# A change to a kernel

A Trainium2 kernel in raw Bass. Each change is traced through the code before it is run; then its result is given, and at the end why.

## The inputs

From the reference program:

~~~python
kernel_name = 'mk_conv_preact_d1_conv_nchw64_r2_faa51e'
_drawn_inputs = setup_inputs
def setup_inputs(seed: int=0):
    np.random.seed(seed)
    _w = jnp.asarray
    def _rec_inputs():
        import jax
        import jax.numpy as jnp
        _gk = jax.random.key(seed)
        x = 7.22e-05 + 1 * jax.random.normal(jax.random.fold_in(_gk, 1), (32, 32, 32, 32), jnp.float32)
        return x
    x = _rec_inputs()
    def _L0_conv_setup():
        import jax, jax.numpy as jnp
        import numpy as np
        PS = 8
        E = 8
        def patchify(x, ps):
            B, C, h, w = x.shape
            nv, nh = (h // ps, w // ps)
            xp = jnp.pad(x, ((0, 0), (0, 0), (1, 1), (1, 1)))
            k = ps + 2
            iv = jnp.arange(nv)[:, None] * ps + jnp.arange(k)[None, :]
            ih = jnp.arange(nh)[:, None] * ps + jnp.arange(k)[None, :]
            win = xp[:, :, iv[:, None, :, None], ih[None, :, None, :]]
            return win.reshape(B * nv * nh, C, k, k)
        def unpatchify(y, h, w, ps):
            y = y[:, :, 1:-1, 1:-1]
            nv, nh = (h // ps, w // ps)
            C = y.shape[1]
            p = y.reshape(-1, C, nv * nh, ps * ps)
            B = p.shape[0]
            p = p.transpose(0, 1, 3, 2)
            p = p.reshape(B, C, ps, ps, nv, nh)
            p = p.transpose(0, 1, 4, 2, 5, 3)
            return p.reshape(B, C, h, w)
        key = jax.random.key(seed)
        k1, k2, k3 = jax.random.split(key, 3)
        C = 32
        x = jax.random.normal(k1, (32, C, 32, 32), dtype=jnp.float32)
        Wg = jax.random.normal(k2, (C, E), dtype=jnp.float32) * 0.05
        bg = jnp.zeros((E,), dtype=jnp.float32)
        Wexp = jax.random.normal(k3, (E, C, C, 3, 3), dtype=jnp.float32) * 0.05
        bexp = jnp.zeros((E, C), dtype=jnp.float32)
        return {'x': x, 'Wg': Wg, 'bg': bg, 'Wexp': Wexp, 'bexp': bexp}
    _L0_conv_all = _L0_conv_setup()
    _L0_conv_in = {k: v for k, v in _L0_conv_all.items() if k in ('Wg', 'bg', 'Wexp', 'bexp')}
    del _L0_conv_all
    return {'x': x, 'L0_conv_Wg': _L0_conv_in['Wg'], 'L0_conv_bg': _L0_conv_in['bg'], 'L0_conv_Wexp': _L0_conv_in['Wexp'], 'L0_conv_bexp': _L0_conv_in['bexp']}
def setup_inputs(seed=0):
    import zlib
    import numpy as np
    out = dict(_drawn_inputs(seed))
    spreads = {'L0_conv_bg': (0.0, 0.1), 'L0_conv_bexp': (0.0, 0.8)}
    factors = {}
    for name, (base, spread) in spreads.items():
        noise = np.random.default_rng([zlib.crc32(name.encode()), seed]).standard_normal(out[name].shape)
        drawn = base * np.exp(spread * noise) if base else spread * noise
        out[name] = jnp.asarray(drawn.astype(out[name].dtype))
    for name, factor in factors.items():
        out[name] = (out[name] * factor).astype(out[name].dtype)
    return out
~~~

## The kernel

This version passes the check below.

~~~python
from contextlib import ExitStack
import concourse.bass as bass
from concourse import mybir
B, C, H, W = 32, 32, 32, 32
E, TAPS, PS = 8, 3, 8
NB = 5
NP = NB * NB
GI, GROUPS = 4, B // 4
GN = GI * NP
PIX = PS * PS
WIN = PS + 2
PITCH = NB * PS + 2
KROWS = PS * WIN
KC = TAPS * C + 1
NW = TAPS * C
WG = C // 16
PARTS = 3
LOT, LOTS = NB, NP // NB
CH = 5
CHUNKS = [(t, min(CH, NW - t)) for t in range(0, NW, CH)]
WARM_UP = 10
C_ID, C_OWN, C_PATCH, C_CODE, C_END = 0, 128, 256, 256 + NP, 384 + NP
ROUTING_AT = {0: "turn", 1: "logits", 6: "select"}
def group_order(has_next):
    chunks = [("chunk", c) for c in range(len(CHUNKS))] if has_next else []
    order = []
    for n in range(NP):
        order.append(("conv", n))
        if has_next and n in ROUTING_AT:
            order.append((ROUTING_AT[n],))
        if n > max(ROUTING_AT) and len(chunks) > 3:
            order.append(chunks.pop(0))
        if n >= LOT and n % LOT == 3:
            order.append(("blocks", n // LOT - 1))
    order.append(("blocks", LOTS - 1))
    order += chunks
    return order + [("channels", 0), ("channels", 1)]
def build(nc, x, wg, bg, wexp, bexp, consts, out):
    fp32, bf16 = mybir.dt.float32, mybir.dt.bfloat16
    ALU, ACT, AX = mybir.AluOpType, mybir.ActivationFunctionType, mybir.AxisListType
    with ExitStack() as ctx:
        def sb(name, shape, dt=fp32):
            return ctx.enter_context(nc.sbuf_tensor(name, shape, dt))
        def bank(name, banks=1):
            return ctx.enter_context(nc.psum_tensor(name, [128, 512 * banks], fp32))
        def sem(name):
            return ctx.enter_context(nc.semaphore(name))
        XG = [sb(f"XG{u}", [128, GN, KROWS]) for u in range(2)]
        WS = [sb(f"WS{u}", [128, GN, NW]) for u in range(2)]
        XR = [sb(f"XR{u}", [128, GI, 256]) for u in range(2)]
        XN = sb("XN", [128, PITCH * PITCH])
        WIND = sb("WIND", [128, NP * WIN * WIN])
        Y = sb("Y", [PIX, GI, NP * C])
        Z = [sb(f"Z{i}", [128, LOT, PIX]) for i in range(2)]
        KEPT = sb("KEPT", [64, GI, 4, C * 4])
        WP = sb("WP", [128, C, TAPS, KC], bf16)
        BT = sb("BT", [128, WG])
        CONST = sb("CONST", [128, C_END])
        IDB = sb("IDB", [128, 128], bf16)
        WGT = sb("WGT", [C, E])
        BG = sb("BG", [128, E])
        STATS = sb("STATS", [128, GROUPS, 12])
        MV = sb("MV", [128, GROUPS, 2])
        VAR, ROOT, RSTD, NEWT = (sb(n, [128, GROUPS]) for n in ("VAR", "ROOT", "RSTD", "NEWT"))
        SUMS = sb("SUMS", [128, NP])
        FEAT = [sb(f"FEAT{u}", [128, C]) for u in range(2)]
        FEATT = sb("FEATT", [C, GN])
        LOGIT, LMINUS, LEXP, LCODE = (sb(n, [128, E]) for n in ("LOGIT", "LMINUS", "LEXP", "LCODE"))
        LMAX, LSUM, LPICK, PROB = (sb(n, [128, 1]) for n in ("LMAX", "LSUM", "LPICK", "PROB"))
        HOT = sb("HOT", [128, 128], bf16)
        PSEL = sb("PSEL", [128, NP])
        HOTT = sb("HOTT", [128, GN], bf16)
        PB = [sb(f"PB{u}", [128, NP]) for u in range(2)]
        XALL = WS[1][:].rearrange("p n w -> p (n w)")[:, 0:GROUPS * H * W].rearrange("p (g f) -> p g f", g=GROUPS)
        XC = WIND[:, 0:H * W]
        ident = CONST[:, C_ID:C_ID + 128]
        WROW = WG * TAPS * KC
        spare = XG[1][:].rearrange("p n k -> p (n k)")
        WR = spare[:, 0:WG * C * 9]
        W0 = spare[:, 1024:1024 + WROW]
        WPART = spare[:, 2048:2048 + PARTS * WROW // 2].bitcast(bf16).rearrange("p (t f) -> p t f", t=PARTS)
        conv_bank = [bank(f"conv_bank{i}") for i in range(2)]
        chunk_bank = [bank(f"chunk_bank{i}") for i in range(2)]
        channels_bank = [bank(f"channels_bank{i}") for i in range(2)]
        blocks_bank = bank("blocks_bank", 2)
        parts_dram = nc.dram_tensor("weight_parts", (PARTS, 128, WROW), bf16).ap()
        windows_dram = [nc.dram_tensor(f"windows{u}", (GI * C * NP, WIN * WIN), fp32).ap() for u in range(2)]
        sums_dram = [nc.dram_tensor(f"sums{u}", (GI * C, NP), fp32).ap() for u in range(2)]
        x_loaded = [sem(f"x_loaded{g}") for g in range(GROUPS)]
        xc_loaded = sem("xc_loaded")
        w_loaded, bias_loaded, small_loaded = sem("w_loaded"), sem("bias_loaded"), sem("small_loaded")
        parts_split, parts_written, wp_loaded = sem("parts_split"), sem("parts_written"), sem("wp_loaded")
        pads_set = sem("pads_set")
        chain = sem("chain")
        var_ready, root_ready, normalised = sem("var_ready"), sem("root_ready"), sem("normalised")
        windows_ready, windows_written = sem("windows_ready"), sem("windows_written")
        sums_ready, sums_written, feat_loaded = sem("sums_ready"), sem("sums_written"), sem("feat_loaded")
        xg_loaded = [sem(f"xg_loaded{u}") for u in range(2)]
        residual_loaded = [sem(f"residual_loaded{u}") for u in range(2)]
        turned, feat_ready, logits_done = sem("turned"), sem("feat_ready"), sem("logits_done")
        centred, exp_done = sem("centred"), sem("exp_done")
        onehot_ready, select_done, select_copied = sem("onehot_ready"), sem("select_done"), sem("select_copied")
        chunk_done, chunk_copied = sem("chunk_done"), sem("chunk_copied")
        conv_done, z_ready = sem("conv_done"), sem("z_ready")
        blocks_done, blocks_copied = sem("blocks_done"), sem("blocks_copied")
        pool_go, pe_go, kept_ready = sem("pool_go"), sem("pe_go"), sem("kept_ready")
        channels_done, out_ready, out_stored = sem("channels_done"), sem("out_ready"), sem("out_stored")
        NCH = len(CHUNKS)
        x_rows = x.rearrange("(g b) c h w -> g (b c) (h w)", b=GI)
        x_rows_all = x.rearrange("b c h w -> (b c) (h w)")
        x_quarters = x.rearrange("b c (v r) w -> (c v) b (r w)", v=4)
        out_quarters = out.rearrange("b c (v r) w -> (c v) b (r w)", v=4)
        block = ctx.enter_context(nc.Block())
        @block.sync
        def _(sp):
            sp.dma_start(XALL[:, 0, :], x_rows[0]).then_inc(x_loaded[0], 16)
            sp.dma_start(WR, wexp.rearrange("e (g c) i h w -> (e g) (c i h w)", c=WG)).then_inc(w_loaded, 16)
            sp.dma_start(BT[:], bexp.rearrange("e (g c) -> (e g) c", c=WG)).then_inc(bias_loaded, 16)
            def write_windows(g, u):
                sp.wait_ge(windows_ready, g + 1)
                sp.dma_start(windows_dram[u].rearrange("(p k) w -> p (k w)", k=NP), WIND[:]
                             ).then_inc(windows_written, 16)
            def read_patches(u):
                for ky in range(TAPS):
                    sp.dma_start(XG[u][ky * C:(ky + 1) * C],
                                 windows_dram[u].rearrange("(n j) w -> j n w", j=C)[:, :, ky * WIN:ky * WIN + KROWS]
                                 ).then_inc(xg_loaded[u], 16)
            def quarters(g, u):
                sp.dma_start(XR[u][:], x_quarters[:, bass.ds(g * GI, GI), :]).then_inc(residual_loaded[u], 16)
            sp.wait_ge(pads_set, 3)
            write_windows(0, 0)
            sp.wait_ge(windows_written, 16)
            read_patches(0)
            for g in range(1, GROUPS):
                sp.dma_start(XALL[:, g, :], x_rows[g]).then_inc(x_loaded[g], 16)
            sp.wait_ge(parts_split, 1)
            sp.dma_start(parts_dram.rearrange("t p f -> p t f"), WPART).then_inc(parts_written, 16)
            sp.wait_ge(parts_written, 16)
            sp.wait_ge(pads_set, 4)
            sp.dma_start(WP[0:PARTS * E].rearrange("p c k m -> p (c k m)"),
                         parts_dram.rearrange("t (e g) f -> (t e) (g f)", g=16)).then_inc(wp_loaded, 16)
            quarters(0, 0)
            write_windows(1, 1)
            sp.wait_ge(pads_set, 5)
            def group(g, u, has_next, has_second, i):
                if has_next:
                    sp.wait_ge(windows_written, g * 16 + 32)
                if has_second:
                    sp.dma_start(XC, x_rows_all[bass.ds((g + 2) * GI * C, GI * C), :]).then_inc(xc_loaded, 16)
                if has_next:
                    read_patches(1 - u)
                    sp.wait_ge(out_stored, g * 32 + 16)
                    quarters(g + 1, 1 - u)
                if has_second:
                    write_windows(g + 2, u)
                for q in range(2):
                    sp.wait_ge(out_ready, g * 2 + q + 1)
                    sp.dma_start(out_quarters[:, bass.ds(g * GI + 2 * q, 2), :],
                                 XR[u][:, 2 * q:2 * q + 2, :]).then_inc(out_stored, 16)
            sp.sem_inc(out_stored, 16)
            with sp.Fori(0, 3) as i:
                for u in range(2):
                    group(i * 2 + u, u, True, True, i)
            group(6, 0, True, False, 3)
            group(7, 1, False, False, 3)
            sp.wait_ge(out_stored, 16 + 32 * GROUPS)
        @block.gpsimd
        def _(pool):
            pool.dma_start(CONST[:], consts).then_inc(small_loaded, 16)
            pool.dma_start(WGT[:], wg).then_inc(small_loaded, 16)
            pool.dma_start(BG[:], bass.AP(bg.tensor, 0, [[0, 128], [1, E]])).then_inc(small_loaded, 16)
            regions = [(XN[:], 0.0), (HOT[:], 0.0), (XG[0][TAPS * C:KC], 1.0), (WP[:], 0.0)]
            for n, (region, value) in enumerate(regions):
                nc.gpsimd.memset(region, value).then_inc(pads_set, 1)
                pool.wait_ge(pads_set, n + 1)
            def features(g, u):
                pool.wait_ge(sums_ready, g + 1)
                pool.sem_inc(pool_go, 1)
                pool.dma_start(sums_dram[u], SUMS[:]).then_inc(sums_written, 16)
                pool.wait_ge(sums_written, g * 16 + 16)
                pool.sem_inc(pool_go, 1)
                pool.dma_start(FEAT[u][0:GN], sums_dram[u].rearrange("p k -> (p k)").rearrange("(n j) -> n j", j=C)
                               ).then_inc(feat_loaded, 16)
            def crop(g):
                done = 0
                for lot in range(LOTS):
                    pool.wait_ge(blocks_copied, g * LOTS + lot + 1)
                    pool.sem_inc(pool_go, 1)
                    whole = (lot + 1) * LOT * C // NP
                    for b in range(GI):
                        kept = nc.gpsimd.tensor_copy(
                            bass.AP(KEPT, b * 16 * C + done * 4, [[GI * 16 * C, PIX], [4 * C, 4], [1, 4 * (whole - done)]]
                                    ).rearrange("p h (c v) -> p h c v", v=4),
                            bass.AP(Y, b * NP * C + done * NP,
                                    [[GI * NP * C, PIX], [1, 4], [NP, whole - done], [NB, 4]]))
                        if lot == LOTS - 1:
                            kept.then_inc(kept_ready, 1)
                    done = whole
            features(0, 0)
            features(1, 1)
            pool.wait_ge(parts_written, 16)
            nc.gpsimd.memset(XG[1][TAPS * C:KC], 1.0).then_inc(pads_set, 1)
            with pool.Fori(0, (GROUPS - 2) // 2) as i:
                for u in range(2):
                    pool.wait_ge(feat_loaded, (i * 2 + u) * 16 + 32)
                    pool.sem_inc(pool_go, 1)
                    features(i * 2 + u + 2, u)
                    crop(i * 2 + u)
            crop(GROUPS - 2)
            crop(GROUPS - 1)
        @block.vector
        def _(dve):
            steps = [0]
            def then_next(ins):
                steps[0] += 1
                ins.then_inc(chain, 1)
                dve.wait_ge(chain, steps[0])
            def restart_chain():
                dve.sem_clear(chain)
                steps[0] = 0
            def statistics(first, end, turn):
                for g in range(first, end):
                    dve.wait_ge(x_loaded[g], 16)
                    for h in range(2):
                        last = nc.vector.bn_stats(STATS[:, g, 6 * h:6 * h + 6], XALL[:, g, 512 * h:512 * (h + 1)])
                then_next(last)
                for g in range(first, end):
                    last = nc.vector.bn_aggr(MV[:, g, :], STATS[:, g, :])
                then_next(last)
                r, t, v = (a[:, first:end] for a in (RSTD, NEWT, VAR))
                nc.vector.tensor_scalar(v, MV[:, first:end, 1], 1e-5, None, ALU.add).then_inc(var_ready, 1)
                dve.wait_ge(root_ready, turn)
                then_next(nc.vector.reciprocal(r, ROOT[:, first:end]))
                then_next(nc.vector.tensor_tensor(t, r, r, ALU.mult))
                then_next(nc.vector.tensor_tensor(t, t, v, ALU.mult))
                then_next(nc.vector.tensor_scalar(t, t, -0.5, 1.5, ALU.mult, ALU.add))
                then_next(nc.vector.tensor_tensor(r, r, t, ALU.mult))
            def normalise(g, rows):
                inside = bass.AP(XN, PITCH + 1, [[PITCH * PITCH, 128], [PITCH, H], [1, W]])
                nc.vector.tensor_scalar(inside, rows.rearrange("p (h w) -> p h w", w=W),
                                        MV[:, bass.ds(g, 1), 0], RSTD[:, bass.ds(g, 1)],
                                        ALU.subtract, ALU.mult).then_inc(normalised, 1)
                dve.wait_ge(normalised, g + 1)
            def windows(g, first, end):
                size = NB * WIN * WIN
                for vi in range(first, end):
                    last = nc.vector.tensor_copy(
                        WIND[:, vi * size:(vi + 1) * size].rearrange("p (h r s) -> p h r s", h=NB, r=WIN),
                        bass.AP(XN, vi * PS * PITCH, [[PITCH * PITCH, 128], [PS, NB], [PITCH, WIN], [1, WIN]]))
                if end == NB:
                    last.then_inc(windows_ready, 1)
            def sums(g):
                dve.wait_ge(windows_ready, g + 1)
                if not isinstance(g, int) or g:
                    dve.wait_ge(sums_written, g * 16)
                nc.vector.tensor_reduce(SUMS[:], WIND[:].rearrange("p (k w) -> p k w", k=NP),
                                        AX.X, ALU.add).then_inc(sums_ready, 1)
            def split_weights():
                then_next(nc.vector.memset(W0, 0.0))
                dve.wait_ge(w_loaded, 16)
                raw = WR.rearrange("p (c i k x) -> p c k i x", c=WG, i=C, k=TAPS)
                w0 = W0.rearrange("p (c x m) -> p c x m", c=WG, x=TAPS)
                for kx in range(TAPS):
                    nc.vector.tensor_copy(w0[:, :, kx, 0:TAPS * C].rearrange("p c (k i) -> p c k i", k=TAPS),
                                          raw[:, :, :, :, kx])
                dve.wait_ge(bias_loaded, 16)
                then_next(nc.vector.tensor_copy(w0[:, :, 0, TAPS * C], BT[:]))
                then_next(nc.vector.tensor_copy(WPART[:, 0, :], W0))
                then_next(nc.vector.tensor_tensor(W0, W0, WPART[:, 0, :], ALU.subtract))
                then_next(nc.vector.tensor_copy(WPART[:, 1, :], W0))
                then_next(nc.vector.tensor_tensor(W0, W0, WPART[:, 1, :], ALU.subtract))
                nc.vector.tensor_copy(WPART[:, 2, :], W0).then_inc(parts_split, 1)
            def turn(g):
                dve.wait_ge(turned, g + 1)
                nc.vector.tensor_copy(FEATT[:], chunk_bank[0][0:C, 0:GN]).then_inc(feat_ready, 1)
            def routing(g):
                dve.wait_ge(logits_done, g + 1)
                then_next(nc.vector.scalar_tensor_tensor(LOGIT[0:GN], chunk_bank[0][0:GN, 128:128 + E],
                                                         1.0 / (WIN * WIN), BG[0:GN], ALU.mult, ALU.add))
                then_next(nc.vector.tensor_reduce(LMAX[0:GN], LOGIT[0:GN], AX.X, ALU.max))
                nc.vector.tensor_scalar(LMINUS[0:GN], LOGIT[0:GN], LMAX[0:GN], None,
                                        ALU.subtract).then_inc(centred, 1)
                dve.wait_ge(centred, g + 1)
                then_next(nc.vector.scalar_tensor_tensor(LCODE[0:GN], LMINUS[0:GN], 0.0,
                                                         CONST[0:GN, C_CODE:C_CODE + E], ALU.is_ge, ALU.mult))
                then_next(nc.vector.tensor_reduce(LPICK[0:GN], LCODE[0:GN], AX.X, ALU.min))
                nc.vector.tensor_scalar(HOT[0:GN], CONST[0:GN, C_CODE:C_CODE + 128], LPICK[0:GN], None, ALU.is_equal)
                dve.wait_ge(exp_done, g + 1)
                then_next(nc.vector.reciprocal(PROB[0:GN], LSUM[0:GN]))
                nc.vector.tensor_scalar(PSEL[0:GN], CONST[0:GN, C_PATCH:C_PATCH + NP], PROB[0:GN], None,
                                        ALU.mult).then_inc(onehot_ready, 1)
            def selection(g, u):
                dve.wait_ge(select_done, g + 1)
                nc.vector.tensor_copy(HOTT[:], chunk_bank[1][:, 0:GN])
                nc.vector.tensor_copy(PB[u][:], chunk_bank[1][:, 128:128 + NP]).then_inc(select_copied, 1)
            def weigh(g, u, lot):
                dve.wait_ge(conv_done, g * LOTS + lot + 1)
                prob = bass.AP(PB[u], lot * LOT, [[NP, 128], [1, LOT], [0, PIX]])
                nc.vector.scalar_tensor_tensor(Z[lot % 2][:],
                                               conv_bank[lot % 2][:, 0:LOT * PIX].rearrange("p (n s) -> p n s", s=PIX),
                                               0.0, prob, ALU.max, ALU.mult).then_inc(z_ready, 1)
            def residual(g, u, q, i):
                dve.wait_ge(residual_loaded[u], 16 * (i + 1))
                dve.wait_ge(channels_done, g * 2 + q + 1)
                cells = XR[u][:, 2 * q:2 * q + 2, :].rearrange("p b (r h s) -> p (b r) h s", h=4, s=PS)
                blocks = channels_bank[q][:].rearrange("p (h r s) -> p r h s", h=4, s=PS)
                nc.vector.tensor_tensor(cells, blocks, cells, ALU.add).then_inc(out_ready, 1)
            statistics(0, 1, 1)
            dve.wait_ge(pads_set, 2)
            normalise(0, XALL[:, 0, :])
            windows(0, 0, NB)
            sums(0)
            split_weights()
            dve.wait_ge(small_loaded, 16 * 3)
            nc.vector.tensor_copy(IDB[:], ident)
            turn(0)
            routing(0)
            selection(0, 0)
            statistics(1, GROUPS, 2)
            dve.wait_ge(windows_written, 16)
            normalise(1, XALL[:, 1, :])
            windows(1, 0, NB)
            sums(1)
            restart_chain()
            def group(g, u, has_next, has_second, i):
                if has_next:
                    turn(g + 1)
                    routing(g + 1)
                weigh(g, u, 0)
                if has_next:
                    selection(g + 1, 1 - u)
                if has_second:
                    dve.wait_ge(xc_loaded, g * 16 + 16)
                    normalise(g + 2, XC)
                weigh(g, u, 1)
                if has_second:
                    windows(g + 2, 0, NB)
                weigh(g, u, 2)
                if has_second:
                    sums(g + 2)
                for lot in range(3, LOTS):
                    weigh(g, u, lot)
                for q in range(2):
                    residual(g, u, q, i)
                restart_chain()
            with dve.Fori(0, 3) as i:
                for u in range(2):
                    group(i * 2 + u, u, True, True, i)
            group(6, 0, True, False, 3)
            group(7, 1, False, False, 3)
        @block.scalar
        def _(act):
            act.wait_ge(var_ready, 1)
            nc.scalar.activation(ROOT[:, 0:1], VAR[:, 0:1], ACT.Sqrt).then_inc(root_ready, 1)
            def exponent(g):
                act.wait_ge(centred, g + 1)
                nc.scalar.activation(LEXP[0:GN], LMINUS[0:GN], ACT.Exp, accum_out=LSUM[0:GN]).then_inc(exp_done, 1)
            def chunk(g, u, c):
                t, n = CHUNKS[c]
                act.wait_ge(chunk_done, g * NCH + c + 1)
                nc.scalar.copy(bass.AP(WS[u], t, [[GN * NW, KC], [1, n], [NW, GN]]),
                               chunk_bank[c % 2][0:KC, 0:n * GN].rearrange("p (t n) -> p t n", n=GN)
                               ).then_inc(chunk_copied, 1)
            def blocks(g, lot):
                act.wait_ge(blocks_done, g * LOTS + lot + 1)
                nc.scalar.copy(Y[:, :, lot * LOT * C:(lot + 1) * LOT * C].rearrange("p b (n c) -> p n b c", c=C),
                               blocks_bank[0:PIX, 0:LOT * 128].rearrange("p (n b c) -> p n b c", n=LOT, b=GI)
                               ).then_inc(blocks_copied, 1)
            exponent(0)
            for c in range(NCH):
                chunk(0, 0, c)
            act.wait_ge(var_ready, 2)
            nc.scalar.activation(ROOT[:, 1:], VAR[:, 1:], ACT.Sqrt).then_inc(root_ready, 1)
            def group(g, u, has_next):
                for step in group_order(has_next):
                    if step[0] == "select":
                        exponent(g + 1)
                    elif step[0] == "chunk":
                        chunk(g + 1, 1 - u, step[1])
                    elif step[0] == "blocks":
                        blocks(g, step[1])
            with act.Fori(0, 3) as i:
                for u in range(2):
                    group(i * 2 + u, u, True)
            group(6, 0, True)
            group(7, 1, False)
        @block.tensor
        def _(pe):
            def turn(g, u):
                pe.wait_ge(feat_loaded, g * 16 + 16)
                nc.tensor.transpose(chunk_bank[0][0:C, 0:GN], FEAT[u][0:GN, :], CONST[0:GN, C_ID:C_ID + GN]
                                    ).then_inc(turned, 1)
            def logits(g):
                pe.wait_ge(feat_ready, g + 1)
                nc.tensor.matmul(chunk_bank[0][0:GN, 128:128 + E], FEATT[:], WGT[:],
                                 start=True, stop=True).then_inc(logits_done, 1)
            def select(g):
                pe.wait_ge(onehot_ready, g + 1)
                nc.tensor.matmul(chunk_bank[1][:, 0:GN], HOT[0:GN, :], IDB[0:GN, 0:GN], start=True, stop=True)
                nc.tensor.matmul(chunk_bank[1][:, 128:128 + NP], CONST[0:GN, C_OWN:C_OWN + 128],
                                 PSEL[0:GN], start=True, stop=True).then_inc(select_done, 1)
            def chunk(g, c):
                t, n = CHUNKS[c]
                if c < 2:
                    pe.wait_ge(select_copied, g + 1)
                else:
                    pe.wait_ge(chunk_copied, g * NCH + c - 1)
                for j in range(n):
                    kx, co = divmod(t + j, C)
                    last = nc.tensor.matmul(chunk_bank[c % 2][0:KC, j * GN:(j + 1) * GN],
                                            WP[:, co, kx, :], HOTT[:], start=True, stop=True)
                last.then_inc(chunk_done, 1)
            def conv(u, n):
                for kx in range(TAPS):
                    for b in range(GI):
                        patch = b * NP + n
                        o = conv_bank[n // LOT % 2][b * C:(b + 1) * C, n % LOT * PIX:(n % LOT + 1) * PIX]
                        taps = bass.AP(XG[u], patch * KROWS + kx, [[GN * KROWS, KC], [WIN, PS], [1, PS]])
                        last = nc.tensor.matmul(o, WS[u][0:KC, patch, kx * C:(kx + 1) * C], taps,
                                                start=kx == 0, stop=kx == TAPS - 1)
                return last
            def blocks(g, lot):
                pe.wait_ge(z_ready, g * LOTS + lot + 1)
                if lot:
                    pe.wait_ge(blocks_copied, g * LOTS + lot)
                pe.sem_inc(pe_go, 1)
                for j in range(LOT):
                    last = nc.tensor.transpose(blocks_bank[0:PIX, j * 128:(j + 1) * 128], Z[lot % 2][:, j, :], ident)
                last.then_inc(blocks_done, 1)
            def channels(g, q):
                for b in range(2):
                    pe.wait_ge(kept_ready, g * GI + 2 * q + b + 1)
                    pe.sem_inc(pe_go, 1)
                    for hi in range(4):
                        at = (hi * 2 + b) * PIX
                        last = nc.tensor.transpose(channels_bank[q][:, at:at + PIX], KEPT[:, 2 * q + b, hi],
                                                   CONST[0:PIX, C_ID:C_ID + PIX])
                last.then_inc(channels_done, 1)
            pe.wait_ge(small_loaded, 16 * 3)
            turn(0, 0)
            logits(0)
            select(0)
            pe.wait_ge(wp_loaded, 16)
            for c in range(NCH):
                chunk(0, c)
            pe.wait_ge(xg_loaded[0], 16 * TAPS)
            dense = WP[:].rearrange("p c k m -> p (c k m)")[:, 0:512]
            for _ in range(WARM_UP):
                nc.tensor.matmul(channels_bank[0][:], IDB[:], dense, start=True, stop=True)
            def group(g, u, has_next, i):
                pe.wait_ge(chunk_copied, (g + 1) * NCH)
                pe.wait_ge(xg_loaded[u], 16 * TAPS * (i + 1))
                for step in group_order(has_next):
                    if step[0] == "conv":
                        last = conv(u, step[1])
                        if step[1] % LOT == LOT - 1:
                            last.then_inc(conv_done, 1)
                    elif step[0] == "turn":
                        turn(g + 1, 1 - u)
                    elif step[0] == "logits":
                        logits(g + 1)
                    elif step[0] == "select":
                        select(g + 1)
                    elif step[0] == "chunk":
                        chunk(g + 1, step[1])
                    elif step[0] == "blocks":
                        blocks(g, step[1])
                    else:
                        channels(g, step[1])
            with pe.Fori(0, 3) as i:
                for u in range(2):
                    group(i * 2 + u, u, True, i)
            group(6, 0, True, 3)
            group(7, 1, False, 3)
def constants():
    import numpy as np
    c = np.zeros((128, C_END), np.float32)
    c[:, C_ID:C_ID + 128] = np.eye(128)
    for b in range(GI):
        for n in range(NP):
            c[b * NP + n, C_OWN + b * C:C_OWN + (b + 1) * C] = 1.0
            c[b * NP + n, C_PATCH + n] = 1.0
    c[:, C_CODE:C_CODE + 128] = 1.0
    for part in range(PARTS):
        c[:, C_CODE + part * E:C_CODE + (part + 1) * E] = np.arange(E) - E
    return c
def kernel(x, L0_conv_Wg, L0_conv_bg, L0_conv_Wexp, L0_conv_bexp):
    import numpy as np
    import concourse.bacc as bacc
    from concourse.bass_utils import run_bass_kernel_spmd
    nc = bacc.Bacc("TRN2", target_bir_lowering=False, num_devices=1)
    given = {"x": x, "wg": L0_conv_Wg, "bg": L0_conv_bg, "wexp": L0_conv_Wexp, "bexp": L0_conv_bexp}
    arrays = {name: np.ascontiguousarray(a) for name, a in given.items()}
    arrays["consts"] = constants()
    args = [nc.dram_tensor(name, a.shape, mybir.dt.from_np(a.dtype), kind="ExternalInput").ap()
            for name, a in arrays.items()]
    out = nc.dram_tensor("out", (B, C, H, W), mybir.dt.float32, kind="ExternalOutput").ap()
    build(nc, *args, out)
    result = run_bass_kernel_spmd(nc, [arrays], core_ids=[0])
    return result.results[0]["out"]
~~~

## The check

Each version is built for the chip and then run in the instruction-level simulator with its race detector on. The run must end, and the outputs must be finite and agree with the reference within bounds. A version can fail by a data race, a semaphore race, a deadlock, NaN or inf, wrong values, a read of memory that it has not written, or a refusal by the build. The simulator fills memory that was never written with NaN and refuses most reads of bytes that still belong to an earlier tile.

## Change 1, to the kernel above

~~~diff
--- before.py
+++ after.py
@@ -20,7 +20,7 @@
 CHUNKS = [(t, min(CH, NW - t)) for t in range(0, NW, CH)]
 WARM_UP = 10
 C_ID, C_OWN, C_PATCH, C_CODE, C_END = 0, 128, 256, 256 + NP, 384 + NP
-ROUTING_AT = {0: "turn", 1: "logits", 6: "select"}
+ROUTING_AT = {4: "turn", 5: "logits", 9: "select"}
 def group_order(has_next):
     chunks = [("chunk", c) for c in range(len(CHUNKS))] if has_next else []
     order = []
@@ -30,6 +30,8 @@
             order.append((ROUTING_AT[n],))
         if n > max(ROUTING_AT) and len(chunks) > 3:
             order.append(chunks.pop(0))
+            if n % 5 == 4:
+                order.append(chunks.pop(0))
         if n >= LOT and n % LOT == 3:
             order.append(("blocks", n // LOT - 1))
     order.append(("blocks", LOTS - 1))
@@ -83,6 +85,7 @@
         chunk_bank = [bank(f"chunk_bank{i}") for i in range(2)]
         channels_bank = [bank(f"channels_bank{i}") for i in range(2)]
         blocks_bank = bank("blocks_bank", 2)
+        FIRST_BANKS = chunk_bank + conv_bank
         parts_dram = nc.dram_tensor("weight_parts", (PARTS, 128, WROW), bf16).ap()
         windows_dram = [nc.dram_tensor(f"windows{u}", (GI * C * NP, WIN * WIN), fp32).ap() for u in range(2)]
         sums_dram = [nc.dram_tensor(f"sums{u}", (GI * C, NP), fp32).ap() for u in range(2)]
@@ -90,11 +93,12 @@
         xc_loaded = sem("xc_loaded")
         w_loaded, bias_loaded, small_loaded = sem("w_loaded"), sem("bias_loaded"), sem("small_loaded")
         parts_split, parts_written, wp_loaded = sem("parts_split"), sem("parts_written"), sem("wp_loaded")
-        pads_set = sem("pads_set")
+        pads_set, ones_set, pool_chain = sem("pads_set"), sem("ones_set"), sem("pool_chain")
         chain = sem("chain")
         var_ready, root_ready, normalised = sem("var_ready"), sem("root_ready"), sem("normalised")
         windows_ready, windows_written = sem("windows_ready"), sem("windows_written")
         sums_ready, sums_written, feat_loaded = sem("sums_ready"), sem("sums_written"), sem("feat_loaded")
+        first_sums_written, first_feat_loaded = sem("first_sums_written"), sem("first_feat_loaded")
         xg_loaded = [sem(f"xg_loaded{u}") for u in range(2)]
         residual_loaded = [sem(f"residual_loaded{u}") for u in range(2)]
         turned, feat_ready, logits_done = sem("turned"), sem("feat_ready"), sem("logits_done")
@@ -103,7 +107,7 @@
         chunk_done, chunk_copied = sem("chunk_done"), sem("chunk_copied")
         conv_done, z_ready = sem("conv_done"), sem("z_ready")
         blocks_done, blocks_copied = sem("blocks_done"), sem("blocks_copied")
-        pool_go, pe_go, kept_ready = sem("pool_go"), sem("pe_go"), sem("kept_ready")
+        pool_go, pe_go, sp_go, kept_ready = sem("pool_go"), sem("pe_go"), sem("sp_go"), sem("kept_ready")
         channels_done, out_ready, out_stored = sem("channels_done"), sem("out_ready"), sem("out_stored")
         NCH = len(CHUNKS)
         x_rows = x.rearrange("(g b) c h w -> g (b c) (h w)", b=GI)
@@ -116,6 +120,8 @@
             sp.dma_start(XALL[:, 0, :], x_rows[0]).then_inc(x_loaded[0], 16)
             sp.dma_start(WR, wexp.rearrange("e (g c) i h w -> (e g) (c i h w)", c=WG)).then_inc(w_loaded, 16)
             sp.dma_start(BT[:], bexp.rearrange("e (g c) -> (e g) c", c=WG)).then_inc(bias_loaded, 16)
+            for g in range(1, 5):
+                sp.dma_start(XALL[:, g, :], x_rows[g]).then_inc(x_loaded[g], 16)
             def write_windows(g, u):
                 sp.wait_ge(windows_ready, g + 1)
                 sp.dma_start(windows_dram[u].rearrange("(p k) w -> p (k w)", k=NP), WIND[:]
@@ -127,23 +133,17 @@
                                  ).then_inc(xg_loaded[u], 16)
             def quarters(g, u):
                 sp.dma_start(XR[u][:], x_quarters[:, bass.ds(g * GI, GI), :]).then_inc(residual_loaded[u], 16)
-            sp.wait_ge(pads_set, 3)
             write_windows(0, 0)
             sp.wait_ge(windows_written, 16)
             read_patches(0)
-            for g in range(1, GROUPS):
+            for g in range(5, GROUPS):
                 sp.dma_start(XALL[:, g, :], x_rows[g]).then_inc(x_loaded[g], 16)
-            sp.wait_ge(parts_split, 1)
-            sp.dma_start(parts_dram.rearrange("t p f -> p t f"), WPART).then_inc(parts_written, 16)
-            sp.wait_ge(parts_written, 16)
-            sp.wait_ge(pads_set, 4)
-            sp.dma_start(WP[0:PARTS * E].rearrange("p c k m -> p (c k m)"),
-                         parts_dram.rearrange("t (e g) f -> (t e) (g f)", g=16)).then_inc(wp_loaded, 16)
             quarters(0, 0)
             write_windows(1, 1)
-            sp.wait_ge(pads_set, 5)
             def group(g, u, has_next, has_second, i):
                 if has_next:
+                    sp.wait_ge(sums_ready, g + 2)
+                    sp.sem_inc(sp_go, 1)
                     sp.wait_ge(windows_written, g * 16 + 32)
                 if has_second:
                     sp.dma_start(XC, x_rows_all[bass.ds((g + 2) * GI * C, GI * C), :]).then_inc(xc_loaded, 16)
@@ -166,18 +166,31 @@
             sp.wait_ge(out_stored, 16 + 32 * GROUPS)
         @block.gpsimd
         def _(pool):
-            pool.dma_start(CONST[:], consts).then_inc(small_loaded, 16)
-            pool.dma_start(WGT[:], wg).then_inc(small_loaded, 16)
-            pool.dma_start(BG[:], bass.AP(bg.tensor, 0, [[0, 128], [1, E]])).then_inc(small_loaded, 16)
-            regions = [(XN[:], 0.0), (HOT[:], 0.0), (XG[0][TAPS * C:KC], 1.0), (WP[:], 0.0)]
-            for n, (region, value) in enumerate(regions):
-                nc.gpsimd.memset(region, value).then_inc(pads_set, 1)
-                pool.wait_ge(pads_set, n + 1)
+            steps = [0]
+            def then_next(ins):
+                steps[0] += 1
+                ins.then_inc(pool_chain, 1)
+                pool.wait_ge(pool_chain, steps[0])
+            def split_weights():
+                pool.wait_ge(pads_set, 1)
+                pool.wait_ge(w_loaded, 16)
+                raw = WR.rearrange("p (c i k x) -> p c k i x", c=WG, i=C, k=TAPS)
+                w0 = W0.rearrange("p (c x m) -> p c x m", c=WG, x=TAPS)
+                for kx in range(TAPS):
+                    nc.gpsimd.tensor_copy(w0[:, :, kx, 0:TAPS * C].rearrange("p c (k i) -> p c k i", k=TAPS),
+                                          raw[:, :, :, :, kx])
+                pool.wait_ge(bias_loaded, 16)
+                then_next(nc.gpsimd.tensor_copy(w0[:, :, 0, TAPS * C], BT[:]))
+                then_next(nc.gpsimd.tensor_copy(WPART[:, 0, :], W0))
+                then_next(nc.gpsimd.tensor_tensor(W0, W0, WPART[:, 0, :], ALU.subtract))
+                then_next(nc.gpsimd.tensor_copy(WPART[:, 1, :], W0))
+                then_next(nc.gpsimd.tensor_tensor(W0, W0, WPART[:, 1, :], ALU.subtract))
+                nc.gpsimd.tensor_copy(WPART[:, 2, :], W0).then_inc(parts_split, 1)
             def features(g, u):
                 pool.wait_ge(sums_ready, g + 1)
                 pool.sem_inc(pool_go, 1)
                 pool.dma_start(sums_dram[u], SUMS[:]).then_inc(sums_written, 16)
-                pool.wait_ge(sums_written, g * 16 + 16)
+                pool.wait_ge(sums_written, g * 16)
                 pool.sem_inc(pool_go, 1)
                 pool.dma_start(FEAT[u][0:GN], sums_dram[u].rearrange("p k -> (p k)").rearrange("(n j) -> n j", j=C)
                                ).then_inc(feat_loaded, 16)
@@ -196,13 +209,15 @@
                         if lot == LOTS - 1:
                             kept.then_inc(kept_ready, 1)
                     done = whole
-            features(0, 0)
+            split_weights()
+            pool.wait_ge(parts_split, 1)
+            nc.gpsimd.memset(XG[0][TAPS * C:KC], 1.0).then_inc(ones_set, 1)
             features(1, 1)
             pool.wait_ge(parts_written, 16)
-            nc.gpsimd.memset(XG[1][TAPS * C:KC], 1.0).then_inc(pads_set, 1)
+            nc.gpsimd.memset(XG[1][TAPS * C:KC], 1.0).then_inc(ones_set, 1)
             with pool.Fori(0, (GROUPS - 2) // 2) as i:
                 for u in range(2):
-                    pool.wait_ge(feat_loaded, (i * 2 + u) * 16 + 32)
+                    pool.wait_ge(feat_loaded, (i * 2 + u) * 16 + 16)
                     pool.sem_inc(pool_go, 1)
                     features(i * 2 + u + 2, u)
                     crop(i * 2 + u)
@@ -251,25 +266,12 @@
                     last.then_inc(windows_ready, 1)
             def sums(g):
                 dve.wait_ge(windows_ready, g + 1)
-                if not isinstance(g, int) or g:
-                    dve.wait_ge(sums_written, g * 16)
+                if isinstance(g, int) and g == 1:
+                    dve.wait_ge(first_sums_written, 16)
+                elif not isinstance(g, int):
+                    dve.wait_ge(sums_written, (g - 1) * 16)
                 nc.vector.tensor_reduce(SUMS[:], WIND[:].rearrange("p (k w) -> p k w", k=NP),
                                         AX.X, ALU.add).then_inc(sums_ready, 1)
-            def split_weights():
-                then_next(nc.vector.memset(W0, 0.0))
-                dve.wait_ge(w_loaded, 16)
-                raw = WR.rearrange("p (c i k x) -> p c k i x", c=WG, i=C, k=TAPS)
-                w0 = W0.rearrange("p (c x m) -> p c x m", c=WG, x=TAPS)
-                for kx in range(TAPS):
-                    nc.vector.tensor_copy(w0[:, :, kx, 0:TAPS * C].rearrange("p c (k i) -> p c k i", k=TAPS),
-                                          raw[:, :, :, :, kx])
-                dve.wait_ge(bias_loaded, 16)
-                then_next(nc.vector.tensor_copy(w0[:, :, 0, TAPS * C], BT[:]))
-                then_next(nc.vector.tensor_copy(WPART[:, 0, :], W0))
-                then_next(nc.vector.tensor_tensor(W0, W0, WPART[:, 0, :], ALU.subtract))
-                then_next(nc.vector.tensor_copy(WPART[:, 1, :], W0))
-                then_next(nc.vector.tensor_tensor(W0, W0, WPART[:, 1, :], ALU.subtract))
-                nc.vector.tensor_copy(WPART[:, 2, :], W0).then_inc(parts_split, 1)
             def turn(g):
                 dve.wait_ge(turned, g + 1)
                 nc.vector.tensor_copy(FEATT[:], chunk_bank[0][0:C, 0:GN]).then_inc(feat_ready, 1)
@@ -305,22 +307,24 @@
                 cells = XR[u][:, 2 * q:2 * q + 2, :].rearrange("p b (r h s) -> p (b r) h s", h=4, s=PS)
                 blocks = channels_bank[q][:].rearrange("p (h r s) -> p r h s", h=4, s=PS)
                 nc.vector.tensor_tensor(cells, blocks, cells, ALU.add).then_inc(out_ready, 1)
+            for n, region in enumerate((W0, XN[:], HOT[:], WP[:])):
+                nc.vector.memset(region, 0.0).then_inc(pads_set, 1)
             statistics(0, 1, 1)
-            dve.wait_ge(pads_set, 2)
+            dve.wait_ge(pads_set, 4)
             normalise(0, XALL[:, 0, :])
             windows(0, 0, NB)
             sums(0)
-            split_weights()
             dve.wait_ge(small_loaded, 16 * 3)
             nc.vector.tensor_copy(IDB[:], ident)
+            statistics(1, 2, 2)
             turn(0)
             routing(0)
             selection(0, 0)
-            statistics(1, GROUPS, 2)
             dve.wait_ge(windows_written, 16)
             normalise(1, XALL[:, 1, :])
             windows(1, 0, NB)
             sums(1)
+            statistics(2, GROUPS, 3)
             restart_chain()
             def group(g, u, has_next, has_second, i):
                 if has_next:
@@ -350,27 +354,43 @@
             group(7, 1, False, False, 3)
         @block.scalar
         def _(act):
-            act.wait_ge(var_ready, 1)
-            nc.scalar.activation(ROOT[:, 0:1], VAR[:, 0:1], ACT.Sqrt).then_inc(root_ready, 1)
+            def root(first, end, turn):
+                act.wait_ge(var_ready, turn)
+                nc.scalar.activation(ROOT[:, first:end], VAR[:, first:end], ACT.Sqrt).then_inc(root_ready, 1)
             def exponent(g):
                 act.wait_ge(centred, g + 1)
                 nc.scalar.activation(LEXP[0:GN], LMINUS[0:GN], ACT.Exp, accum_out=LSUM[0:GN]).then_inc(exp_done, 1)
-            def chunk(g, u, c):
+            def chunk(g, u, c, banks=chunk_bank):
                 t, n = CHUNKS[c]
                 act.wait_ge(chunk_done, g * NCH + c + 1)
                 nc.scalar.copy(bass.AP(WS[u], t, [[GN * NW, KC], [1, n], [NW, GN]]),
-                               chunk_bank[c % 2][0:KC, 0:n * GN].rearrange("p (t n) -> p t n", n=GN)
+                               banks[c % len(banks)][0:KC, 0:n * GN].rearrange("p (t n) -> p t n", n=GN)
                                ).then_inc(chunk_copied, 1)
             def blocks(g, lot):
                 act.wait_ge(blocks_done, g * LOTS + lot + 1)
                 nc.scalar.copy(Y[:, :, lot * LOT * C:(lot + 1) * LOT * C].rearrange("p b (n c) -> p n b c", c=C),
                                blocks_bank[0:PIX, 0:LOT * 128].rearrange("p (n b c) -> p n b c", n=LOT, b=GI)
                                ).then_inc(blocks_copied, 1)
+            act.dma_start(CONST[:], consts).then_inc(small_loaded, 16)
+            act.dma_start(WGT[:], wg).then_inc(small_loaded, 16)
+            act.dma_start(BG[:], bass.AP(bg.tensor, 0, [[0, 128], [1, E]])).then_inc(small_loaded, 16)
+            root(0, 1, 1)
+            act.wait_ge(parts_split, 1)
+            act.dma_start(parts_dram.rearrange("t p f -> p t f"), WPART).then_inc(parts_written, 16)
+            act.wait_ge(parts_written, 16)
+            act.wait_ge(pads_set, 4)
+            act.dma_start(WP[0:PARTS * E].rearrange("p c k m -> p (c k m)"),
+                          parts_dram.rearrange("t (e g) f -> (t e) (g f)", g=16)).then_inc(wp_loaded, 16)
+            act.wait_ge(sums_ready, 1)
+            act.dma_start(sums_dram[0], SUMS[:]).then_inc(first_sums_written, 16)
+            act.wait_ge(first_sums_written, 16)
+            act.dma_start(FEAT[0][0:GN], sums_dram[0].rearrange("p k -> (p k)").rearrange("(n j) -> n j", j=C)
+                          ).then_inc(first_feat_loaded, 16)
+            root(1, 2, 2)
             exponent(0)
             for c in range(NCH):
-                chunk(0, 0, c)
-            act.wait_ge(var_ready, 2)
-            nc.scalar.activation(ROOT[:, 1:], VAR[:, 1:], ACT.Sqrt).then_inc(root_ready, 1)
+                chunk(0, 0, c, FIRST_BANKS)
+            root(2, GROUPS, 3)
             def group(g, u, has_next):
                 for step in group_order(has_next):
                     if step[0] == "select":
@@ -387,7 +407,6 @@
         @block.tensor
         def _(pe):
             def turn(g, u):
-                pe.wait_ge(feat_loaded, g * 16 + 16)
                 nc.tensor.transpose(chunk_bank[0][0:C, 0:GN], FEAT[u][0:GN, :], CONST[0:GN, C_ID:C_ID + GN]
                                     ).then_inc(turned, 1)
             def logits(g):
@@ -399,15 +418,15 @@
                 nc.tensor.matmul(chunk_bank[1][:, 0:GN], HOT[0:GN, :], IDB[0:GN, 0:GN], start=True, stop=True)
                 nc.tensor.matmul(chunk_bank[1][:, 128:128 + NP], CONST[0:GN, C_OWN:C_OWN + 128],
                                  PSEL[0:GN], start=True, stop=True).then_inc(select_done, 1)
-            def chunk(g, c):
+            def chunk(g, c, banks=chunk_bank):
                 t, n = CHUNKS[c]
-                if c < 2:
+                if c < len(banks):
                     pe.wait_ge(select_copied, g + 1)
                 else:
-                    pe.wait_ge(chunk_copied, g * NCH + c - 1)
+                    pe.wait_ge(chunk_copied, g * NCH + c + 1 - len(banks))
                 for j in range(n):
                     kx, co = divmod(t + j, C)
-                    last = nc.tensor.matmul(chunk_bank[c % 2][0:KC, j * GN:(j + 1) * GN],
+                    last = nc.tensor.matmul(banks[c % len(banks)][0:KC, j * GN:(j + 1) * GN],
                                             WP[:, co, kx, :], HOTT[:], start=True, stop=True)
                 last.then_inc(chunk_done, 1)
             def conv(u, n):
@@ -437,13 +456,15 @@
                                                    CONST[0:PIX, C_ID:C_ID + PIX])
                 last.then_inc(channels_done, 1)
             pe.wait_ge(small_loaded, 16 * 3)
+            pe.wait_ge(first_feat_loaded, 16)
             turn(0, 0)
             logits(0)
             select(0)
             pe.wait_ge(wp_loaded, 16)
             for c in range(NCH):
-                chunk(0, c)
+                chunk(0, c, FIRST_BANKS)
             pe.wait_ge(xg_loaded[0], 16 * TAPS)
+            pe.wait_ge(ones_set, 2)
             dense = WP[:].rearrange("p c k m -> p (c k m)")[:, 0:512]
             for _ in range(WARM_UP):
                 nc.tensor.matmul(channels_bank[0][:], IDB[:], dense, start=True, stop=True)
@@ -456,6 +477,7 @@
                         if step[1] % LOT == LOT - 1:
                             last.then_inc(conv_done, 1)
                     elif step[0] == "turn":
+                        pe.wait_ge(feat_loaded, g * 16 + 16)
                         turn(g + 1, 1 - u)
                     elif step[0] == "logits":
                         logits(g + 1)
~~~

### Trace

1. Hunks in order.
 - `ROUTING_AT` becomes 4/5/9, and one extra chunk is popped when `n % 5 == 4`. This list drives both PE and ACT.
 - `FIRST_BANKS` names chunk_bank plus conv_bank.
 - New semaphores: `ones_set`, `pool_chain`, `first_sums_written`, `first_feat_loaded`, `sp_go`.
 - SP loads XALL groups 1 to 4 early, loses its pads_set waits and the parts/WP DMAs, and gains a `sums_ready` wait in each group.
 - Pool loses the constant DMAs and four memsets, and gains `split_weights` on W0, WR and WPART. Its `sums_written` and `feat_loaded` thresholds drop by 16.
 - DVE gains four memsets, splits `statistics` into 0, 1 and 2..7, and has new waits in `sums`.
 - ACT issues the constants, parts, WP, first sums and first FEAT DMAs, and has three `root` calls.
 - PE: `chunk` takes banks, the `feat_loaded` wait moves to the group body, and it waits for `ones_set` 2.

2. Weights on Pool: is W0 zeroed before the copies? DVE's first memset is W0, `.then_inc(pads_set, 1)`, and Pool holds at `pool.wait_ge(pads_set, 1)`. Only DVE increments pads_set, so value 1 means W0. WROW = 2·3·97 = 582, so W0 occupies elements 1024..1605 of XG[1], WR 0..575 and WPART 2048..2920, all disjoint. All operands are SBUF, with three free dims at most, so the rule that GpSimd cannot touch PSUM is respected. The subtractions are separated by `then_next`. The three kx copies are followed by the bias copy, whose completion is awaited. Every core keeps to its own 16 partitions, and the Trainium skill calls the GpSimd queue strict FIFO, per core, so the stale-read warning about a different core's partitions does not reach this chain.

3. Does `read_patches(1)` overwrite WPART in XG[1] while the parts DMA reads it? SP in group 0 waits `sums_ready` 2, set by `sums(1)`. DVE reaches that after `turn(0)`, which needs PE's transpose, which needs `first_feat_loaded`. ACT issues that DMA only after `act.wait_ge(parts_written, 16)`. The chain closes.

4. Ones rows and padding: XG[0] row 96 and XG[1] row 96 each raise `ones_set`; PE waits for 2 before any conv. The XG[1] row is set after `pool.wait_ge(parts_written, 16)`. WP is zeroed by DVE's fourth memset, and ACT waits pads_set 4 before loading rows 0..23. XN is covered by `dve.wait_ge(pads_set, 4)`. Every read has a writer before it.

5. Renumbered sums. features(1) takes `sums_written` from 0 to 16 and waits 16; features(2) takes it to 32; features(7) to 112. `sums(2)` waits (2−1)·16 = 16, so SUMS has been copied out. `sums(1)` waits `first_sums_written`. PE's turn(1) waits `feat_loaded` 16, and turn(7) at g=6 waits 112 = 7·16. The counts agree.

6. XC overwrites WIND: SP waits `sums_ready` g+2 and `windows_written` g·16+32, so both the reduce and the DRAM write of group g+1 are finished. This closes for g=0 (2 and 32) and for g=5 (7 and 112).

7. First chunks over four banks: c<4 waits `select_copied` 1; c=4 waits chunk_copied 4+1−4 = 1, meaning the copy out of bank 0; c=19 waits 16, the copy of chunk 15 in the same bank 3. ACT uses the same `c % len(banks)`. The write is 5·100 = 500 columns, within a bank. Group 0 waits chunk_copied 20 before conv touches conv_bank. No bank conflict.

8. Prologue progress: DVE `statistics(1, 2, 2)` waits root_ready 2. ACT reaches `root(1, 2, 2)` after parts_split (Pool, needing pads_set 1 and loads) and sums_ready 1 (DVE, already passed). `routing(0)` needs `exponent(0)`, next on ACT. `statistics(2, GROUPS, 3)` needs root_ready 3, after ACT's 20 chunk copies, which need PE chunks, which need select_copied and wp_loaded. No cycle. XALL (WS[1]) is last read before var_ready 3, and ACT writes WS[1] only from the loop on.

9. The new `group_order(True)`, traced by hand:
 - n=0..3: conv only.
 - n=4: conv 4, turn.
 - n=5: conv 5, logits.
 - n=6, 7: conv.
 - n=8: conv 8, then `n >= LOT and n % LOT == 3` gives blocks 0.
 - n=9: conv 9, select.
 - n=10: conv 10, then the first chunk.
 In the old order, select stood at n=6, ahead of blocks 0 at n=8. Now blocks 0 stands ahead of select. Does any engine rely on the old relation?

10. ACT in group 0 follows that list: turn and logits do nothing there, so its first item is `blocks(0, 0)`, which waits `blocks_done` 1. Only afterwards comes select, `exponent(1)`, which waits `centred` 2 and raises exp_done to 2.

11. DVE in group 0 is unchanged in order: `turn(g + 1)`, `routing(g + 1)`, `weigh(g, u, 0)`, then selection. PE supplies turned 2 after conv 4 and logits_done 2 after conv 5, so routing(1) starts. It raises centred to 2, computes LCODE, LPICK and HOT, then stops at `dve.wait_ge(exp_done, g + 1)` with g=1, that is exp_done ≥ 2. The prologue's exponent(0) left it at 1.

12. PE in group 0: after logits come conv 6, 7 and 8, then `blocks(0, 0)`, which waits `z_ready` ≥ 1. z_ready is raised only by `weigh`, and the first weigh sits after routing(1) on DVE.

13. Closing the ring: DVE waits exp_done 2 from ACT's exponent(1). ACT is held before it, at blocks_done 1 from PE's blocks(0, 0). PE is held at z_ready 1 from DVE's weigh(0, 0, 0), which sits behind the held routing(1). Could another increment release any of them? exp_done comes only from `exponent`, blocks_done only from PE `blocks`, z_ready only from `weigh`; no other engine touches the three. Each engine takes its own waits in program order, so the hold does not depend on timing.

14. Remaining order effects: chunk pops run from n=10 with one extra at n=14 and 19, stopping when three are left of 20, with the rest appended. PE and ACT use the same list, so chunk order itself agrees. Pool waits on blocks_copied and SP on out_ready, and both stall behind the ring.

15. Forecast: steps 2 to 8 found the prologue ordered, so the run should reach loop group 0. There DVE, ACT and PE wait on each other on every schedule, because the move of select from 6 to 9 puts ACT's exponent behind blocks 0 while DVE still does routing before its first weigh. A deadlock is expected as the first failure.

Verdict before the run: it deadlocks (chance of passing: 2 in 100).

### Result

The version deadlocked.

~~~text
DeadlockException: Deadlock detected!
simulate(): machine quiescent with 8 timeline(s) still parked — deadlock:
  Core 0: DVE waits for ACT, ACT waits for PE, PE waits for DVE.
  The program has branches, so an instruction said to be still to come may never run.
  Core 0: DVE is stuck at I-575 (Reciprocal, kernel.py:291): exp_done (Sem137) is 1 and must be >= 2. ACT I-869 (Activation, kernel.py:362) would add 1, but comes 2 instructions after I-865, where ACT is stuck; 2 more instructions would add to it.
  Core 0: ACT is stuck at I-865 (TensorCopy, kernel.py:371): blocks_done (Sem145) is 0 and must be >= 1. PE I-1426 (Matmult, kernel.py:447) would add 1, but comes 5 instructions after I-1421, where PE is stuck; 19 more instructions would add to it.
  Core 0: PE is stuck at I-1421 (EventSemaphore, just before kernel.py:447): z_ready (Sem144) is 0 and must be >= 1. DVE I-583 (TensorScalarPtr, kernel.py:301) would add 1, but comes 3 instructions after I-575, where DVE is stuck; 19 more instructions would add to it.
  Core 0: PL is stuck at I-253 (EventSemaphore, just before kernel.py:192): sums_ready (Sem124) is 2 and must be >= 3. DVE I-625 (TensorReduce, kernel.py:273) would add 1, but comes 20 instructions after I-575, where DVE is stuck; 1 more instruction would add to it.
  Core 0: SP is stuck at I-117 (DMACopy, kernel.py:127): windows_ready (Sem122) is 2 and must be >= 3. DVE I-614 (TensorCopy, kernel.py:262) would add 1, b
~~~

## Trying a fix

Step 13 found this ring: DVE at `exp_done` 1 of 2, ACT at `blocks_done` 0 of 1, PE at `z_ready` 0 of 1. Step 9 names the line, `9: "select"`. The repair tried here puts select ahead of blocks 0 for ACT and PE alike.

~~~diff
--- before.py
+++ after.py
@@ -21,5 +21,5 @@
 WARM_UP = 10
 C_ID, C_OWN, C_PATCH, C_CODE, C_END = 0, 128, 256, 256 + NP, 384 + NP
-ROUTING_AT = {4: "turn", 5: "logits", 9: "select"}
+ROUTING_AT = {4: "turn", 5: "logits", 8: "select"}
 def group_order(has_next):
     chunks = [("chunk", c) for c in range(len(CHUNKS))] if has_next else []
~~~

At n=8 `group_order` appends select before blocks 0, so ACT runs `exponent(g + 1)` first and DVE passes routing to its first `weigh`. PE's select needs only `onehot_ready`. Chunks start at n=9 with two; 17 are popped by n=22 and three remain for the end. Chunk 0 waits for `selection`, which follows that `weigh`, so no new ring forms. The risk is a race in the loop, which the deadlock kept from running. Chance of passing: 89 in 100.

The patched version passed the check.

The run confirms that the ring is gone and that the loop finishes in the simulator; the patched version was not run on a chip. The patch cures the fault and keeps most of the delayed select. "For ACT and PE alike" asks too much: PE's `blocks(0, 0)` needs only the `weigh` ahead of `selection`, so with a list of its own PE's select could stay at n=9. Step 9 lists "conv 9, select", not the quoted line.

## Why change 1 failed

The code's own order decides: each engine meets its waits in program order, so a wait whose missing increments all lie behind another wait of the same ring never ends. Before the change, select at n=6 stood ahead of blocks 0 at n=8, which let ACT's exponent free DVE's routing. A chip would hang too, since the semaphore waits are in the program; not run there.

The trace in hindsight. The forecast was right. Steps 9 to 13 decided it, and the message confirms them. Reaching loop group 0 also bears out step 8, that the prologue makes progress.

Step 14 is false in its count: `len(chunks) > 3` is not tested again before the extra `chunks.pop(0)`, so at n=24, with four chunks left, both pops run; the extras fall at n=14, 19 and 24, and two of the 20 are left, not three. PE and ACT share the list, so this does not touch the ring. Step 14 also misplaces the other two engines: the message has Pool at `sums_ready` 2 of 3 and SP at `windows_ready` 2 of 3, before either reaches its wait on `blocks_copied` or `out_ready`. Step 1 is wrong that SP gains the `sums_ready` wait in each group: it stands under `if has_next`, so group 7 has none. Neither slip touches the ring.

The deadlock left the later loop trips untested in the failing version; the patched version shows only that the simulator accepts them with select at n=8, where three chunks are left for the end. Step 14 named no second fault, and the run showed none.

To carry over. When a shared step list is reordered, walk each engine's list against the fixed order of an engine that does not use it, here DVE's routing before its first weigh, and check that no step which needs a result of that engine, directly or through another engine, stands ahead of a step that the engine must wait for before it gives that result.
